# A change to a kernel

A Trainium2 kernel in raw Bass. Each change is traced through the code before it is run; then its result is given, and at the end why.

## The inputs

From the reference program:

~~~python
kernel_name = 'mk_perceiver_d2_seqx_r8_3d9806'
~~~

The reference program's inputs, by name, type and shape:

~~~text
x: float32 [32, 32, 128]
ctx_1024: float32 [32, 257, 128]
L0_attn_Wk: float32 [128, 128]
L0_attn_Wv: float32 [128, 128]
L0_attn_Wr: float32 [128, 128]
L0_attn_Wo: float32 [128, 128]
L0_attn_time_decay: float32 [128]
L0_attn_time_first: float32 [128]
L0_attn_time_mix_key: float32 [128]
L0_attn_time_mix_value: float32 [128]
L0_attn_time_mix_receptance: float32 [128]
L0_ffn_shared_up: float32 [512, 128]
L0_ffn_shared_gate: float32 [512, 128]
L0_ffn_shared_down: float32 [128, 512]
L0_ffn_routed_up: float32 [7, 512, 128]
L0_ffn_routed_gate: float32 [7, 512, 128]
L0_ffn_routed_down: float32 [7, 128, 512]
L0_ffn_router_w: float32 [7, 128]
L1_xattn_w1: float32 [128, 512]
L1_xattn_b1: float32 [512]
L1_xattn_w2: float32 [512, 128]
L1_xattn_b2: float32 [128]
L1_xattn_g1: float32 [128]
L1_xattn_beta1: float32 [128]
L1_xattn_g2: float32 [128]
L1_xattn_beta2: float32 [128]
L1_xattn_g3: float32 [128]
L1_xattn_beta3: float32 [128]
L1_attn_Wq: float32 [128, 128]
L1_attn_bq: float32 [128]
L1_attn_Wk: float32 [128, 128]
L1_attn_bk: float32 [128]
L1_attn_Wv: float32 [128, 128]
L1_attn_bv: float32 [128]
L1_attn_Wo: float32 [128, 128]
L1_attn_bo: float32 [128]
L1_attn_Whel: float32 [16, 64, 8]
L1_attn_bhel: float32 [16, 64]
L1_ffn_gate: float32 [128, 16]
L1_ffn_W1: float32 [16, 128, 256]
L1_ffn_b1: float32 [16, 256]
L1_ffn_W2: float32 [16, 256, 128]
L1_ffn_b2: float32 [16, 128]
~~~

## The kernel

This version passes the check below. Parts that the changes do not touch are left out, as marked.

~~~python
import math
from contextlib import ExitStack
import concourse.bass as bass
from concourse import mybir
F32 = mybir.dt.float32
F32R = mybir.dt.float32r
BF16 = mybir.dt.bfloat16
I32 = mybir.dt.int32
ALU = mybir.AluOpType
ACT = mybir.ActivationFunctionType
AX = mybir.AxisListType
P = 128
NSEQ, T, D = 32, 32, 128
NT = NSEQ * T // P
HT = NT // 2
HN = HT * P
SPT = P // T
SPH = SPT * HT
S = 257
EPS = 1e-5
NE0, FF0, TOP0 = 8, 512, 2
# ... lines 22 to 46 left out
def build(nc, d):
    with ExitStack() as ctx:
# ... lines 49 to 54 left out
        bank = [turn[k][:, :] for k in range(2)] + [pair[k][:, j, :] for k in range(3) for j in range(2)]
# ... lines 56 to 62 left out
        zerob = sb("zerob", [P, P], BF16)
        cq, ck = sb("cq", [P, 1]), sb("ck", [P, 1])
        X = sb("X", [P, NT, D])
# ... lines 66 to 85 left out
        yTh, yTl = sb("yTh", [P, NT * P], F32R), sb("yTl", [P, NT * P], F32R)
# ... lines 87 to 89 left out
        g3b = sb("g3b", [P, NT * P], BF16)
        wraw = sb("wraw", [P, W0C])
        wh = [sb(f"wh{k}", [P, W0C], F32R) for k in range(2)]
        wl = [sb(f"wl{k}", [P, W0C], F32R) for k in range(2)]
        xch = [sb(f"xch{k}", [P, HN], F32R) for k in range(2)]
        xcl = [sb(f"xcl{k}", [P, HN], F32R) for k in range(2)]
        ph = [sb(f"ph{k}", [P, HN], F32R) for k in range(2)]
        pl = [sb(f"pl{k}", [P, HN], F32R) for k in range(2)]
# ... lines 98 to 101 left out
        def mcol(name, k=0, n=None):
            a, w = MAT_AT[name]
            return mat[:, a + k:a + k + (w if n is None else n)]
# ... lines 105 to 108 left out
        def half(buf, h):
            return buf[:, h * HT:(h + 1) * HT, :].rearrange("p t h -> p (t h)")
        def yt(h):
            return YT[:, h * HN:(h + 1) * HN]
        def blk(ap, i):
            return ap[:, i * P:(i + 1) * P]
# ... lines 115 to 124 left out
        rw = lambda h: rexp(h, 0)
# ... lines 126 to 132 left out
        aslot = lambda k: arena[:, k * HN:(k + 1) * HN]
        rot = lambda n: aslot(n % 8)
        dot_q, dot_k = (lambda u: aslot(8 + u % 2)), (lambda u, k: aslot(10 + 2 * k + u % 2))
        rslot = lambda k: arena_r[:, k * HN:(k + 1) * HN]
# ... lines 137 to 142 left out
        vb_at = [Y2b[:, 0:HN], wraw[:, 0:HN], arena[:, 30 * HN:31 * HN], arena[:, 31 * HN:32 * HN],
                 Y2b[:, HN:2 * HN], wraw[:, HN:2 * HN], wraw[:, 2 * HN:3 * HN], slot(17)]
        vb = lambda t: vb_at[t]
        bias_at, ones = [ph[0], ph[1], pl[0]], pl[1]
        def hel_bias(k):
            r, c = (0, k) if k < 12 else (32, k - 12)
            return blk(bias_at[c // 4], c % 4), ones[:, 8 * r:8 * r + 256]
        def own_banks(rows):
            return pair[2][rows, :, :].rearrange("p j (i k t) -> p j i k t", i=2, k=2)[:, :, :, :, rows]
        def own_scores(u, p, rows):
            return sx(u)[rows, :].rearrange("p (i j k t) -> p j i k t", i=4, j=2, k=2)[:, :, 2 * p:2 * p + 2]
# ... lines 154 to 166 left out
        y_hi, y_lo = sem("y_hi"), sem("y_lo")
        c_scores, c_max, c_probs, c_key, c_ptr, c_pT, c_out, c_x = (
            sem("c_" + n) for n in ("scores", "max", "probs", "key", "ptr", "pT", "out", "x"))
        k_turned, k_seq, k_spread, k_key = (sem("k_" + n) for n in ("turned", "seq", "spread", "key"))
        r_decay = sem("r_decay")
        r_omt, r_w, r_kvr, r_er, r_arg, r_relu, r_exp, r_rw, r_out = (
# ... lines 173 to 179 stand in the diff
        h_e, h_eh, h_ec, h_hel, h_sq, h_n2, h_inv, h_norm, h_d, h_dq, h_dk, h_v, h_vb = (
            sem("h_" + n) for n in ("e", "eh", "ec", "hel", "sq", "n2", "inv", "norm", "d", "dq", "dk", "v", "vb"))
        h_s, h_sxa, h_sxd, h_sub, h_exp, h_sum, h_et, h_ets, h_pv, h_o, h_out, h_x = (
            sem("h_" + n) for n in ("s", "sxa", "sxd", "sub", "exp", "sum", "et", "ets", "pv", "o", "out", "x"))
        moe = [{n: sem(f"moe{k}_{n}") for n in (
            "wload", "whi", "wsplit", "gbc", "xcm", "xch", "xcp", "gate", "mm", "act", "mul", "hi", "prod", "down",
            "copied", "back", "x")} for k in range(2)]
        stored = sem("stored")
# ... lines 188 to 194 stand in the diff
        FREE0 = {"mul": 2, "prod": 4, "down": 2, "xcm": 2, "mm": 2 * NF0, "act": 1}
        FREE1 = {"mul": 2 * NF1, "prod": 4, "down": 4, "act": 4}
        SUMMED = [[len(s) * (n - 1) + at + 1 + free["down"] for at in last]
                  for s, n, last, free in ((STEPS0, NE0 // 2, LAST0, FREE0), (STEPS1, NE1 // 4, LAST1, FREE1))]
        WC = FF0
# ... lines 200 to 207 stand in the diff
            eng.nop(nofuse=True)
        block = ctx.enter_context(nc.Block())
        @block.sync
        def _(sp):
            xv = d["x"].rearrange("(t p) h -> p t h", p=P)
            sp.dma_start(X[:, :, :], xv).then_inc(x_loaded, 16)
            sp.dma_start(con[:, :], d["con"]).then_inc(con_loaded, 16)
            sp.dma_start(zlast[:, :], d["zlast"].rearrange("s t h -> s (t h)")).then_inc(zl_loaded, 16)
            for t in range(NT):
                sp.dma_start(zT[:, SPT * t:SPT * t + SPT, :], d["zT"][t]).then_inc(zT_loaded[t], 16)
                sp.dma_start(z[:, SPT * t:SPT * t + SPT, :, :], d["z"][t]).then_inc(z_loaded[t], 16)
# ... lines 219 to 224 stand in the diff
            for k, (w, cols, n) in enumerate(((d["w0"], W0C, NE0), (d["w1"], W1C, NE1 // 2))):
                m = moe[k]
                if k == 1:
# ... lines 228 to 234 stand in the diff
                        .then_inc(m["wload"], 16)
            ov = d["out"].rearrange("(t p) h -> p t h", p=P)
            for h in range(2):
                sp.wait_ge(moe[1]["x"], h + 1)
                sp.dma_start(ov[:, h * HT:(h + 1) * HT, :], X[:, h * HT:(h + 1) * HT, :]).then_inc(stored, 16)
            sp.wait_ge(stored, 32)
        @block.tensor
        def _(pe):
            turns = [0]
            def turn4(src):
# ... lines 245 to 249 left out
                for i in range(HT):
                    last = pe.transpose(blk(bank[n % 2], i), src(i), ident)
                last.then_inc(tr_done, 1)
                return n + 1
            def mm3(out, ah, al, bh, bl, start, stop):
                pe.matmul(out, ah, bh, start=start, stop=False)
                pe.matmul(out, ah, bl, start=False, stop=False)
                return pe.matmul(out, al, bh, start=False, stop=stop)
            def cross(call, between=None):
                def scores(t):
                    u = NT * call + t
# ... lines 261 to 268 left out
                def turn_probs(t):
                    u = NT * call + t
# ... lines 271 to 274 left out
                    for c in range(2):
                        last = pe.transpose(blk(b, c), blk(cprobs(t), c), ident)
                    last.then_inc(c_ptr, 1)
                def weigh(t):
                    u = NT * call + t
# ... lines 280 to 291 left out
                for t in range(NT + 1):
                    if t < NT:
                        turn_probs(t)
                    if between is not None:
# ... lines 296 to 300 left out
            def logits(name, ne, call, tiles):
                for t in tiles:
                    last = pe.matmul(LOGITS[call][:, t * NE1:t * NE1 + ne], blk(YT, t), mcol(name), start=True, stop=True)
                last.then_inc(m_logits, 1)
            def turn_gates(rows, call):
# ... lines 306 to 312 stand in the diff
                pe.wait_ge(m["copied"], h + 1)
                for i in range(HT):
                    last = pe.transpose(blk(BACK[h], i), blk(moe_copy(h), i), ident)
                last.then_inc(m["back"], 1)
# ... lines 317 to 369 stand in the diff
                def spread(i, q):
                    k, h, f = STEPS1[q % len(STEPS1)]
                    expert = 4 * i + q // (2 * NF1)
                    pe.wait_ge(m["mul"], len(STEPS1) * i + q - 2 * NF1 + NF1 + FREE1["mul"])
                    own_wait(pe)
                    pe.matmul(bank[h], selb[:, bass.ds(expert + (NE0 + 1), 1)].to_broadcast([P, P]),
                              g3b[:, h * HN:(h + 1) * HN], start=True, stop=True).then_inc(m["gbc"], 1)
                def up(i, q):
                    k, h, f = STEPS1[q % len(STEPS1)]
                    base = len(STEPS1) * i
                    cols = slice(h * HN, (h + 1) * HN)
                    if h == 0 and f == 0 and k % 2 == 0:
                        pe.wait_ge(m["wsplit"], WCH1 * (2 * i + q // (4 * NF1) + 1))
                    pe.wait_ge(m["act"], base + q - 3 + FREE1["act"])
                    a = slice((k % 2) * 2 * FF1 + f * P, (k % 2) * 2 * FF1 + (f + 1) * P)
                    mm3(UP1[q % 4], wh[k // 2][:, a], wl[k // 2][:, a], yTh[:, cols], yTl[:, cols], True, True)\
                        .then_inc(m["mm"], 1)
                def down(i, q, whole):
                    k, h, f = STEPS1[q]
                    pe.wait_ge(m["prod"], len(STEPS1) * i + q + 1 + FREE1["prod"])
                    c = slice((k % 2) * 2 * FF1 + FF1 + f * P, (k % 2) * 2 * FF1 + FF1 + (f + 1) * P)
                    mm3(acc[h], wh[k // 2][:, c], wl[k // 2][:, c], ph4[q % 4], pl4[q % 4], False, whole)\
                        .then_inc(m["down"], 1)
                pe.wait_ge(y_lo, 6)
                for q in range(3):
                    up(0, q)
                pe.wait_ge(m_shift, 2)
                for h in range(2):
                    pe.matmul(acc[h], zerob[:, :], g3b[:, h * HN:(h + 1) * HN], start=True, stop=False)
                turn_gates(3 * NE1, 1)
                for h in range(2):
                    pe.wait_ge(m_g3, 3 + h)
                    spread(0, 2 * h)
                for h in range(2):
                    pe.wait_ge(m_gf, h + 1)
                    pe.matmul(acc[h], mb2[:, :], g3f[:, h * HN:(h + 1) * HN], start=False, stop=False)
                def body(i, last):
                    for q in range(len(STEPS1)):
                        if not last or q + 3 < len(STEPS1):
                            if (q + 3) % NF1 == 0:
                                spread(i, q + 3)
                            up(i, q + 3)
                        down(i, q, last and q in LAST1)
                bodies(pe, NE1 // 4, body)
                for h in range(2):
                    turn_back(m, h)
            def spread_keys():
# ... lines 417 to 419 left out
                for h in range(2):
                    pe.matmul(bank[4 + h], seqT[:, :], zlast[:, h * HN:(h + 1) * HN], start=True, stop=True)\
# ... lines 422 to 442 left out
            mixed(1, 0)
            mixed(0, 2)
            pe.wait_ge(c_x, NT)
# ... lines 446 to 461 stand in the diff
                for i in range(HT):
                    y = blk(yt(h), i)
                    last = pe.matmul(blk(bank[2 + h], i), y, y, start=True, stop=True)
                last.then_inc(a_scores, 1)
            for h in range(2):
                n = turn4(lambda i: blk(sprob(h), i))
                pe.wait_ge(feat_ready, n)
                for i in range(HT):
                    last = pe.matmul(blk(bank[6 + h], i), blk(spT(h), i), Y[:, h * HT + i, :], start=True, stop=True)
# ... lines 471 to 480 left out
            for h in range(2):
# ... lines 482 to 484 left out
                for f in range(FFD // P):
# ... lines 486 to 490 left out
                    pe.matmul(bank[2 + u % 2], blk(mcol("dw1"), f), yt(h), start=True, stop=True).then_inc(f_h, 1)
                pe.wait_ge(f_relu, (h + 1) * (FFD // P))
                pe.wait_ge(c_pT, 2 * NT)
                for i in range(HT):
                    for f in range(FFD // P):
                        last = pe.matmul(blk(bank[4 + h], i), blk(hid(h), f * HT + i), blk(mcol("dw2"), f),
# ... lines 497 to 505 left out
            def dots(u, w):
                h, g = HEL[u]
                cols = slice(h * HN, (h + 1) * HN)
# ... lines 509 to 524 left out
                mm3(bank[w], blk(xch[w], g), blk(xcl[w], g), yTh[:, cols], yTl[:, cols], True, True).then_inc(h_d, 1)
            def rotate(u, w, j):
# ... lines 527 to 532 left out
                cols = slice((pr // 4) * 256, (pr // 4 + 1) * 256)
# ... lines 534 to 540 left out
            def score(u, p):
# ... lines 542 to 550 left out
                for i in range(2):
                    cols = slice((2 * p + i) * P, (2 * p + i + 1) * P)
                    for k in range(2):
                        for n, (a, b) in enumerate(((rot(4 * u + k), rot(4 * u + 2 + k)), (dot_q(u), dot_k(u, k)))):
                            for j in range(2):
                                rows = slice(64 * j, 64 * j + 64)
# ... lines 557 to 608 left out
            for u in range(len(HEL) + 2):
                if u % 4 == 0 and u < len(HEL):
                    pe.wait_ge(y_lo, 3 + u // 4)
# ... lines 612 to 631 left out
                if 2 <= u <= 5:
# ... lines 633 to 638 left out
                    else:
                        for t in (2 * (u - 4), 2 * (u - 4) + 1):
                            values(HT + t, blk(bank[0], t))
# ... lines 642 to 651 left out
            for h in range(2):
# ... lines 653 to 656 left out
                logits("gate", NE1, 1, range(h * HT, (h + 1) * HT))
            moe1()
        @block.scalar
        def _(act):
            count = {"turn": 0, "step": 0, "norm": 0}
            def step(ins):
                count["step"] += 1
                ins.then_inc(act_step, 1)
                act.wait_ge(act_step, count["step"])
            def copy_turned(dst):
# ... lines 667 to 669 left out
                act.activation(dst, bank[n % 2], ACT.Copy).then_inc(feat_ready, 1)
            def inverse_std(*halves):
                hs = slice(halves[0] * HT, (halves[-1] + 1) * HT)
                count["norm"] += 1
                act.wait_ge(n_var, count["norm"])
                step(act.activation(ry[:, hs], mv[:, hs, 1], ACT.Ln, bias=eps[:, :]))
                act.activation(ry[:, hs], ry[:, hs], ACT.Exp, scale=-0.5).then_inc(n_inv, 1)
            def round_turned(h):
# ... lines 678 to 683 stand in the diff
            act.wait_ge(eps_ready, 1)
            act.wait_ge(k_turned, 1)
            act.activation(seqT[:, :], bank[6][0:SPT, 0:P], ACT.Copy).then_inc(k_seq, 1)
            inverse_std(0, 1)
            act.preload_act_table(ACT.Gelu_apprx_tanh)
            for h in range(2):
                act.wait_ge(k_spread, h + 1)
                act.activation(half(zkey, h), bank[4 + h], ACT.Copy).then_inc(k_key, 1)
# ... lines 692 to 701 left out
            for g, (w, mix) in enumerate((("Wk", "tmk"), ("Wv", "tmv"), ("Wr", "tmr"))):
                act.activation(mix_w(0, g), mcol(w), ACT.Copy, scale=vcol(mix)).then_inc(r_w, 1)
                act.activation(mix_w(1, g), mcol(w), ACT.Copy, scale=omt[:, g:g + 1]).then_inc(r_w, 1)
# ... lines 705 to 710 stand in the diff
                act.wait_ge(r_relu, 2 * h + 1)
                act.activation(rexp(h, 0), rexp(h, 0), ACT.Relu, bias=step_bias[:, 0:1]).then_inc(r_relu, 1)
                act.activation(rexp(h, 1), rexp(h, 1), ACT.Exp, scale=-1.0).then_inc(r_exp, 1)
# ... lines 714 to 720 left out
                inverse_std(h)
                copy_turned(yt(h))
                round_turned(h)
# ... lines 724 to 748 stand in the diff
                    if 0 <= c < WCH0 and not (last and k == 1):
                        weights_hi(m, 2 * i + k + 1, (k + 1) % 2, c, 2 * NF0 * (2 * i + k) + FREE0["down"])
                    act.wait_ge(m["mul"], base + q + 1 + FREE0["mul"])
                    act.wait_ge(m["down"], base + q + FREE0["down"] - 1)
                    if last and q == len(STEPS0) - 1:
                        act.preload_act_table_set(LN_EXP)
                    act.activation(ph[q % 2][:, :], UP0[q % 4], ACT.Copy).then_inc(m["hi"], 1)
                    if last and q == len(STEPS0) - NF0:
                        copy_sum(m, 0)
# ... lines 758 to 768 stand in the diff
                copy_turned(yt(h))
            for h in range(2):
                act.wait_ge(a_masked, h + 1)
                for i in range(HT):
                    t = h * HT + i
                    last = act.activation(blk(sprob(h), i), blk(smask(h), i), ACT.Exp, bias=nmx[:, t:t + 1],
# ... lines 775 to 789 left out
            for h in range(2):
                copy_turned(yt(h))
                act.wait_ge(c_key, 2 * NT)
                for f in range(FFD // P):
                    u = h * (FFD // P) + f
                    act.wait_ge(f_h, u + 1)
                    act.activation(hid(h)[:, f * HN:(f + 1) * HN], bank[2 + u % 2], ACT.Relu,
# ... lines 797 to 799 left out
            def squares(m):
                if m >= 2:
                    act.wait_ge(h_n2, m - 1)
                for j in range(2):
                    n = 2 * m + j
                    act.wait_ge(h_hel, n + 1)
                    act.activation(sq(m)[:, j * HN:(j + 1) * HN], bank[2 + n % 4], ACT.Square).then_inc(h_sq, 1)
# ... lines 807 to 810 left out
            def extract(u, p):
# ... lines 812 to 814 left out
                for j in (2, 3):
                    rows = slice(T * j, T * j + T)
# ... lines 817 to 830 left out
            for u in range(len(HEL) + 2):
# ... lines 832 to 850 left out
                if u >= 2:
# ... lines 852 to 854 left out
                    act.activation(ets(u - 2), bank[0], ACT.Copy).then_inc(h_ets, 1)
# ... lines 856 to 874 left out
            act.sem_inc(m["act"], FREE1["act"])
# ... lines 876 to 880 left out
            def relu(i, q):
                base = len(STEPS1) * i
                m = moe[1]
                act.wait_ge(m["mm"], base + q + 1)
                act.wait_ge(m["mul"], base + q - 1 + FREE1["mul"])
# ... lines 886 to 890 left out
            def body1(i, last):
                m, base = moe[1], len(STEPS1) * i
                for q in range(len(STEPS1)):
                    act.wait_ge(m["mul"], base + q + 1 + FREE1["mul"])
                    act.wait_ge(m["down"], base + q - 3 + FREE1["down"])
                    act.activation(ph4[q % 4], UP1[q % 4], ACT.Copy).then_inc(m["hi"], 1)
# ... lines 897 to 900 left out
            for h in range(2):
                act.wait_ge(m_g3, 3 + h)
                c = slice(h * HN, (h + 1) * HN)
                act.activation(g3f[:, c], g3b[0:3 * NE1, c], ACT.Copy).then_inc(m_gf, 1)
            bodies(act, NE1 // 4, body1)
# ... lines 906 to 908 left out
        def _(pool):
            pool.memset(zerob[:, :], 0.0)
# ... lines 911 to 916 left out
            pool.memset(g3b[:, :], 0.0)
# ... lines 918 to 925 left out
            pool.sem_inc(const_ready, 1)
            def y_rest(h, n):
                pool.wait_ge(y_hi, n)
                c = slice(h * HN, (h + 1) * HN)
                pool.tensor_tensor(yTl[:, c], YT[:, c], yTh[:, c].bitcast(F32), ALU.subtract).then_inc(y_lo, 1)
            def weights_lo(m, nch, load, k):
                for c in range(nch):
                    cols = slice(c * WC, (c + 1) * WC)
                    pool.wait_ge(m["whi"], nch * load + c + 1)
                    pool.tensor_tensor(wl[k][:, cols], wraw[:, cols], wh[k][:, cols].bitcast(F32), ALU.subtract)\
                        .then_inc(m["wsplit"], 1)
            def pool_body0(i, last):
# ... lines 938 to 946 stand in the diff
            for b in bias_at:
                pool.memset(b[:, :].bitcast(F32), 0.0)
            pool.memset(ones[:, :].bitcast(F32), 0.0).then_inc(pool_step, 1)
# ... lines 950 to 953 left out
            parts = [(wh[0][:, :], wl[0][:, :], mcol("Whel", 0, W0C)),
                     (wh[1][:, 0:HN], wl[1][:, 0:HN], mcol("Whel", W0C, HN)),
                     (xch[0][:, :], xcl[0][:, :], mcol("WqD")), (xch[1][:, :], xcl[1][:, :], mcol("WkD"))]
# ... lines 957 to 962 left out
            def add_squares(m):
# ... lines 964 to 967 left out
                pool.tensor_tensor(n2(m).rearrange("p (j m) -> p j m", j=2), s4[:, :, 0], s4[:, :, 1], ALU.add)\
# ... lines 969 to 974 left out
            def split_pair(load, k, free):
                m = moe[1]
                pool.wait_ge(m["wload"], 16 * load + 16)
                if free is not None:
                    pool.wait_ge(m["down"], free)
                for c in range(WCH1):
                    cols = slice(c * WC, (c + 1) * WC)
                    own_wait(pool)
                    pool.tensor_copy(wh[k][:, cols], wraw[:, cols]).then_inc(m["whi"], 1)
                for c in range(WCH1):
                    cols = slice(c * WC, (c + 1) * WC)
                    pool.wait_ge(m["whi"], WCH1 * load + c + 1)
                    pool.tensor_tensor(wl[k][:, cols], wraw[:, cols], wh[k][:, cols].bitcast(F32), ALU.subtract)\
                        .then_inc(m["wsplit"], 1)
# ... lines 989 to 997 left out
        def _(dve):
            count = {"step": 0, "norm": 0}
            def step(ins):
                count["step"] += 1
                ins.then_inc(dve_step, 1)
                dve.wait_ge(dve_step, count["step"])
# ... lines 1004 to 1039 left out
            def cross(call, between=None):
                def top(t):
                    dve.wait_ge(c_scores, NT * call + t + 1)
# ... lines 1043 to 1045 left out
                def last_key(t):
# ... lines 1047 to 1051 left out
                    dve.scalar_tensor_tensor(v, zkey[:, t, :], weight, v, ALU.mult, ALU.add).then_inc(c_key, 1)
                def result(t):
                    dve.wait_ge(c_key, NT * call + t + 1)
                    dve.wait_ge(c_out, NT * call + t + 1)
                    o = bank[6 + t % 2]
                    if call == 0:
                        dve.tensor_tensor(X[:, t, :], o[:, 0:D], X[:, t, :], ALU.add).then_inc(c_x, 1)
                    else:
                        dve.scalar_tensor_tensor(Y2[:, t, :], o[:, 0:D], ssum[:, t:t + 1], Y2[:, t, :],
                                                 ALU.mult, ALU.add).then_inc(c_x, 1)
                if call == 1:
                    top(0)
                    top(1)
                for t in range(NT + 2):
                    if t < NT:
                        u = NT * call + t
# ... lines 1068 to 1074 left out
                    if between is not None:
                        between(t)
                    if call == 1 and t + 2 < NT:
                        top(t + 2)
                dve.wait_ge(c_x, (call + 1) * NT)
            def over_experts(v, ne):
                return v[:, :].rearrange("p (t a) -> p t a", a=1).to_broadcast([P, NT, ne])
            def softmax_router(ne, r0, call):
                dve.wait_ge(m_logits, 2 * call + 2)
                lg = LOGITS[call][:, 0:NT * NE1].rearrange("p (t e) -> p t e", e=NE1)[:, :, 0:ne]
                step(dve.tensor_reduce(gs1[:, :], lg, AX.X, ALU.max))
                dve.tensor_tensor(gq[:, :, 0:ne], lg, over_experts(gs1, ne), ALU.subtract).then_inc(m_shift, 1)
                dve.wait_ge(m_exp, call + 1)
                step(dve.tensor_reduce(gs1[:, :], gq[:, :, 0:ne], AX.X, ALU.add))
                step(dve.reciprocal(gs1[:, :], gs1[:, :]))
                step(dve.tensor_tensor(gp[:, :, r0:r0 + ne], gq[:, :, 0:ne], over_experts(gs1, ne), ALU.mult))
            def keep_top(k, ne, r0, rev):
# ... lines 1092 to 1094 left out
                for j in range(k):
                    step(dve.tensor_reduce(gs1[:, :], qv, AX.X, ALU.max))
                    step(dve.tensor_tensor(rv, qv, over_experts(gs1, ne), ALU.is_equal))
                    step(dve.tensor_tensor(rv, rv, order, ALU.mult))
                    step(dve.tensor_reduce(gs1[:, :], rv, AX.X, ALU.max))
                    step(dve.tensor_tensor(rv, rv, over_experts(gs1, ne), ALU.is_equal))
# ... lines 1101 to 1107 stand in the diff
                step(dve.tensor_tensor(r, g, p3[0], ALU.subtract))
# ... lines 1109 to 1117 stand in the diff
                dve.wait_ge(m["back"], h + 1)
                dve.tensor_tensor(half(X, h), BACK[h], half(X, h), ALU.add).then_inc(m["x"], 1)
            dve.wait_ge(x_loaded, 16)
            layernorm((0, 1), X, Y)
            dve.wait_ge(k_key, 2)
            var = [0, 0]
            def first_half(t):
                if t == 5:
                    dve.wait_ge(c_x, HT)
                    var[0] = statistics((0,), X)
                if t == NT:
                    normal((0,), X, Y, var[0])
            cross(0, first_half)
            var[1] = statistics((1,), X)
# ... lines 1132 to 1136 left out
            step(dve.tensor_tensor(step_bias[:, 0:1], tdn[:, :], vcol("tf"), ALU.add))
            dve.tensor_scalar(step_bias[:, 1:2], step_bias[:, 0:1], -1.0, None, ALU.mult)
            step(dve.tensor_scalar(tdt.rearrange("p (b t) -> p b t", t=T), newseq, tdn[:, :], None, ALU.add))
            normal((1,), X, Y, var[1])
            mx, num, den = (r[:, 1:HN + 1] for r in run)
            mxp, nump, denp = (r[:, 0:HN] for r in run)
            for h in range(2):
                K, past, kept = bank[2 + 3 * h], rexp(h, 0), rexp(h, 2)
                dve.wait_ge(r_kvr, 2 * h + 1)
                step(dve.tensor_tensor_scan(mx, tdt, K, NEG, ALU.add, ALU.max))
                step(dve.scalar_tensor_tensor(past, mxp, vcol("tf"), K, ALU.subtract, ALU.subtract))
                step(dve.tensor_scalar(kept, past, -FAR, None, ALU.max))
                dve.memset(first(past), NEG).then_inc(r_arg, 1)
# ... lines 1150 to 1156 stand in the diff
                V, kv, top = bank[3 + 3 * h], rmix(h, 0), rmix(h, 1)
                dve.wait_ge(r_kvr, 3 * h + 2)
                dve.wait_ge(r_exp, 3 * h + 2)
                step(dve.tensor_tensor(kv, E2S, V, ALU.mult))
                dve.tensor_tensor_scan(num, E1S, kv, 0.0, ALU.mult, ALU.add)
                dve.tensor_tensor_scan(den, E1S, E2S, 0.0, ALU.mult, ALU.add)
# ... lines 1163 to 1166 left out
                dve.tensor_tensor(later(top), later(nump), later(top), ALU.add)
                step(dve.tensor_tensor(later(E), later(denp), later(E), ALU.add))
                if h == 1:
                    normal((0,), X, Y, var[0])
                dve.wait_ge(r_er, h + 1)
                step(dve.scalar_tensor_tensor(mo, rmix(h, 2), 1.0, E, ALU.add, ALU.mult))
                step(dve.reciprocal(mo, mo))
                dve.tensor_tensor(rw(h), top, mo, ALU.mult).then_inc(r_rw, 1)
# ... lines 1175 to 1191 stand in the diff
            def input_lo(un, g):
# ... lines 1193 to 1200 stand in the diff
                dve.wait_ge(m["act"], base + q + 1 + FREE0["act"])
                dve.wait_ge(m["mm"], base + q + 1 + FREE0["mm"])
# ... lines 1203 to 1215 stand in the diff
                        gated(i, q + 1)
                    dve.wait_ge(m["hi"], len(STEPS0) * i + q + 1)
                    dve.tensor_tensor(pl[q % 2][:, :], UP0[q % 4], ph[q % 2][:, :].bitcast(F32), ALU.subtract)\
# ... lines 1219 to 1227 stand in the diff
                dve.wait_ge(m["x"], h + 1)
                normal((h,), X, Y, statistics((h,), X))
            for h in range(2):
                hs = slice(h * HT, (h + 1) * HT)
# ... lines 1232 to 1234 left out
                step(dve.tensor_tensor(s3, bank[2 + h].rearrange("p (t k) -> p t k", t=HT), causal, ALU.add))
                step(dve.tensor_reduce(nmx[:, hs], s3, AX.X, ALU.max))
                dve.tensor_scalar(nmx[:, hs], nmx[:, hs], -float(D) ** -0.5, None, ALU.mult).then_inc(a_masked, 1)
            for h in range(2):
                hs = slice(h * HT, (h + 1) * HT)
                dve.wait_ge(tok_ready, 9 + h)
                step(dve.reciprocal(ssum[:, hs], ssum[:, hs]))
            def attended(h):
                dve.wait_ge(a_out, h + 1)
                for i in range(HT):
                    t = h * HT + i
                    last = dve.scalar_tensor_tensor(Y2[:, t, :], blk(bank[6 + h], i), ssum[:, t:t + 1], Y[:, t, :],
                                                    ALU.mult, ALU.add)
# ... lines 1248 to 1264 left out
            def stage_bias():
                dve.wait_ge(bias_loaded, 16)
                dve.wait_ge(bias_zero, 2)
                for c, b in enumerate(bias_at):
                    raw = wraw[0:34, c * HN:(c + 1) * HN]
# ... lines 1270 to 1273 left out
            def decoder_sum(h):
# ... lines 1275 to 1281 left out
                dve.tensor_tensor(half(Y2, h), bank[4 + h], half(Y2, h), ALU.add).then_inc(f_sum, 1)
# ... lines 1283 to 1300 left out
            def mask_dot(u):
# ... lines 1302 to 1306 left out
                dve.tensor_scalar(dot_k(u, 1), bank[1], bias, ccol("maskB"), ALU.add, ALU.mult).then_inc(h_dk, 1)
            def extract(u, p):
# ... lines 1309 to 1311 left out
                for j in (0, 1):
                    rows = slice(T * j, T * j + T)
                    last = dve.tensor_copy(own_scores(u, p, rows), own_banks(rows))
                last.then_inc(h_sxd, 1)
            def normalise(m):
# ... lines 1317 to 1319 left out
                for j in range(2):
                    n = 2 * m + j
                    inv = n2(m)[:, j * 256:(j + 1) * 256].rearrange("p (b s) -> p b s", s=T // 2)
                    for c in range(2):
                        out = rot(n).rearrange("p (b c s) -> p c b s", c=2, s=T // 2)[:, c]
                        src = bank[2 + n % 4][:, c * 256:(c + 1) * 256].rearrange("p (b s) -> p b s", s=T // 2)
# ... lines 1326 to 1347 left out
            def result(u):
# ... lines 1349 to 1351 left out
                for j in range(SPT):
                    rows = slice(T * j, T * j + T)
                    inv = hsum(u)[rows, :].rearrange("p (i s a) -> p i s a", i=4, a=1).to_broadcast([T, HT, 4, HD])
                    src = bank[1][rows, :].rearrange("p (i b s x) -> p b i s x", i=4, b=4, s=4)[:, j]
# ... lines 1356 to 1358 left out
                if g == 3:
                    dve.wait_ge(h_o, u + 1)
                    v = Y[:, h * HT:(h + 1) * HT, :]
                    dve.tensor_tensor(v, v, along("bv"), ALU.add).then_inc(tok_ready, 1)
                    xv = X[:, h * HT:(h + 1) * HT, :]
                    step(dve.tensor_tensor(xv, xv, along("bo"), ALU.add))
            def add_out(h):
                dve.wait_ge(h_out, h + 1)
                dve.tensor_tensor(half(X, h), bank[1], half(X, h), ALU.add).then_inc(h_x, 1)
# ... lines 1368 to 1407 left out
            dve.sem_inc(m["mul"], FREE1["mul"])
            dve.sem_inc(m["prod"], FREE1["prod"])
# ... lines 1410 to 1417 left out
            def weigh(i, q):
# ... lines 1419 to 1423 left out
                dve.tensor_tensor(UP1[q % 4], act_out[q % 2], bank[h], ALU.mult).then_inc(m["mul"], 1)
            def body1(i, last):
                for q in range(len(STEPS1)):
# ... lines 1427 to 1429 left out
                    dve.tensor_tensor(pl4[q % 4], UP1[q % 4], ph4[q % 4].bitcast(F32), ALU.subtract)\
                        .then_inc(m["prod"], 1)
# ... lines 1432 to 1435 left out
def kernel(**inputs):
# ... lines 1437 to 1482 left out
    rows = {"g1": a["L1_xattn_g1"], "be1": a["L1_xattn_beta1"], "g2": a["L1_xattn_g2"], "be2": a["L1_xattn_beta2"],
# ... lines 1484 to 1506 left out
    gate = np.concatenate([a["L0_ffn_shared_gate"][None], a["L0_ffn_routed_gate"]])
    up = np.concatenate([a["L0_ffn_shared_up"][None], a["L0_ffn_routed_up"]])
    down = np.concatenate([a["L0_ffn_shared_down"][None], a["L0_ffn_routed_down"]])
    down = down.transpose(0, 2, 1).reshape(NE0, FF0 // P, P, D).transpose(0, 2, 1, 3).reshape(NE0, P, FF0)
# ... lines 1511 to 1529 left out
~~~

## The check

Each version is built for the chip and then run in the instruction-level simulator with its race detector on. The run must end, and the outputs must be finite and agree with the reference within bounds. A version can fail by a data race, a semaphore race, a deadlock, NaN or inf, wrong values, a read of memory that it has not written, or a refusal by the build. The simulator fills memory that was never written with NaN and refuses most reads of bytes that still belong to an earlier tile.

## Change 1, to the kernel above

~~~diff
--- before.py
+++ after.py
@@ -173,7 +173,8 @@
             sem("r_" + n) for n in ("omt", "w", "kvr", "er", "arg", "relu", "exp", "rw", "out"))
         m_logits, m_shift, m_exp, m_parts, m_gT, m_g3, m_gf = (
             sem("m_" + n) for n in ("logits", "shift", "exp", "parts", "gT", "g3", "gf"))
-        LOGITS, GATES_T = [bank[4], bank[6]], [bank[3:5], bank[0:2]]
+        LOGITS, MIXED_OUT = [bank[0], bank[6]], [bank[2], bank[6]]
+        GATES_T = [[bank[0].bitcast(BF16)[:, h * HN:(h + 1) * HN] for h in range(2)], [bank[h].bitcast(BF16) for h in range(2)]]
         a_scores, a_masked, a_out, a_y2 = (sem("a_" + n) for n in ("scores", "masked", "out", "y2"))
         f_h, f_relu, f_out, f_sum = (sem("f_" + n) for n in ("h", "relu", "out", "sum"))
         h_w, bias_loaded, h_bias, bias_zero = sem("h_w"), sem("bias_loaded"), sem("h_bias"), sem("bias_zero")
@@ -188,7 +189,7 @@
         NF0, NF1 = FF0 // P, FF1 // P
         STEPS0 = [(k, h, f) for k in range(2) for h in range(2) for f in range(NF0)]
         STEPS1 = [(k, h, f) for k in range(4) for h in range(2) for f in range(NF1)]
-        GBC0, GATE0, UP0 = bank[0], bank[2], [bank[1], bank[3], bank[4], bank[5]]
+        GBC0, GATE0, UP0 = bank[0], bank[2], [bank[3], bank[4], bank[5], bank[1]]
         UP1 = bank[2:6]
         BACK = [bank[0], bank[3]]
         LAST0, LAST1 = ((len(s) - n - 1, len(s) - 1) for s, n in ((STEPS0, NF0), (STEPS1, NF1)))
@@ -200,8 +201,10 @@
         WCH0, WCH1 = W0C // WC, W1C // WC
         ph4 = [b[:, 0:HN] for b in ph] + [b[:, W1C:W1C + HN] for b in wh]
         pl4 = [b[:, 0:HN] for b in pl] + [b[:, W1C:W1C + HN] for b in wl]
-        def bodies(eng, n, body):
-            with eng.Fori(0, n - 1) as i:
+        def bodies(eng, n, body, peeled=0):
+            for i in range(peeled):
+                body(i, False)
+            with eng.Fori(peeled, n - 1) as i:
                 body(i, False)
             body(n - 1, True)
         def own_wait(eng):
@@ -219,6 +222,7 @@
             sp.dma_start(vec[:, :], d["vec"]).then_inc(rw_loaded, 16)
             n = MAT_AT["dw1"][0]
             sp.dma_start(mat[:, 0:n], d["mat"][:, 0:n]).then_inc(rw_loaded, 16)
+            sp.dma_start(wraw[:, :], d["w0"][0]).then_inc(moe[0]["wload"], 16)
             sp.dma_start(mat[:, n:MAT_W], d["mat"][:, n:MAT_W]).then_inc(par_loaded, 16)
             sp.dma_start(row[:, :], d["row"].to_broadcast([P, ROW_W])).then_inc(par_loaded, 16)
             sp.dma_start(mb2[:, :], d["mb2"]).then_inc(par_loaded, 16)
@@ -228,7 +232,7 @@
                     sp.wait_ge(moe[0]["wsplit"], NE0 * WCH0)
                     sp.dma_start(wraw[0:34, :], d["hbias"]).then_inc(bias_loaded, 16)
                     sp.wait_ge(h_pv, len(HEL))
-                sp.dma_start(wraw[:, 0:cols], w[0]).then_inc(m["wload"], 16)
+                    sp.dma_start(wraw[:, 0:cols], w[0]).then_inc(m["wload"], 16)
                 with sp.Fori(1, n) as e:
                     sp.wait_ge(m["wsplit"], (WCH0, WCH1)[k] * e)
                     sp.dma_start(wraw[:, 0:cols], w[bass.ds(e, 1), :, :].rearrange("e p n -> p (e n)"))\
@@ -306,7 +310,7 @@
                 pe.wait_ge(m_parts, call + 1)
                 for h in range(2):
                     for i in range(HT):
-                        last = pe.transpose(blk(GATES_T[call][h].bitcast(BF16), i)[0:rows, :],
+                        last = pe.transpose(blk(GATES_T[call][h], i)[0:rows, :],
                                             parts_of(rows // 3)[:, h * HT + i, :], identb[:, :])
                     last.then_inc(m_gT, 1)
             def turn_back(m, h):
@@ -317,53 +321,75 @@
             acc = [bank[6], bank[7]]
             def moe0():
                 m = moe[0]
-                def spread(expert, un, g=None):
+                def spread(expert, un, g):
                     h = un % 2
                     if g is not None:
                         pe.wait_ge(m["xcp"], g)
                     own_wait(pe)
                     pe.matmul(GBC0, selb[:, bass.ds(expert, 1)].to_broadcast([P, P]),
                               g3b[:, h * HN:(h + 1) * HN], start=True, stop=True).then_inc(m["gbc"], 1)
+                def gate(i, q):
+                    k, h, f = STEPS0[q % len(STEPS0)]
+                    pe.wait_ge(m["act"], len(STEPS0) * i + q + FREE0["act"])
+                    a, cols = slice(f * P, (f + 1) * P), slice(h * HN, (h + 1) * HN)
+                    mm3(GATE0, wh[k][:, a], wl[k][:, a], yTh[:, cols], yTl[:, cols], True, True)\
+                        .then_inc(m["gate"], 1)
+                def value(q, xh, xl):
+                    k, h, f = STEPS0[q % len(STEPS0)]
+                    b = slice(FF0 + f * P, FF0 + (f + 1) * P)
+                    mm3(UP0[q % 4], wh[k][:, b], wl[k][:, b], xh, xl, True, True).then_inc(m["mm"], 1)
+                def shared_value(q):
+                    cols = slice(STEPS0[q][1] * HN, (STEPS0[q][1] + 1) * HN)
+                    value(q, yTh[:, cols], yTl[:, cols])
                 def up(i, q, last=False):
                     k, h, f = STEPS0[q % len(STEPS0)]
-                    expert = 2 * i + q // (2 * NF0)
+                    shared = isinstance(i, int) and i == 0 and q < 2 * NF0
+                    expert, un = 2 * i + q // (2 * NF0), q // NF0
                     if h == 0 and f == 0:
                         pe.wait_ge(m["wsplit"], WCH0 * (expert + 1))
-                    if f == 1 and not (last and q > len(STEPS0) - NF0):
-                        spread(2 * i + (q // NF0 + 1) // 2, q // NF0 + 1, 4 * i + q // NF0 + 1)
-                    pe.wait_ge(m["act"], len(STEPS0) * i + q + FREE0["act"])
-                    a, b = slice(f * P, (f + 1) * P), slice(FF0 + f * P, FF0 + (f + 1) * P)
-                    cols = slice(h * HN, (h + 1) * HN)
-                    mm3(GATE0, wh[k][:, a], wl[k][:, a], yTh[:, cols], yTl[:, cols], True, True)\
-                        .then_inc(m["gate"], 1)
+                    if f == 1 and not (last and q > len(STEPS0) - NF0) and not (shared and h == 0):
+                        spread(2 * i + (un + 1) // 2, un + 1, None if shared else 4 * i + un - 1)
+                    gate(i, q)
+                    if shared:
+                        shared_value(q)
+                        return
                     if f == 0:
-                        pe.wait_ge(m["xcp"], 4 * i + q // NF0 + 1)
-                    mm3(UP0[q % 4], wh[k][:, b], wl[k][:, b], xch[h][:, :], xcl[h][:, :], True, True)\
-                        .then_inc(m["mm"], 1)
+                        pe.wait_ge(m["xcp"], 4 * i + un - 1)
+                    value(q, xch[h][:, :], xcl[h][:, :])
                 def down(i, q, whole):
                     k, h, f = STEPS0[q]
+                    opens = isinstance(i, int) and i == 0 and q in (0, NF0)
                     pe.wait_ge(m["prod"], len(STEPS0) * i + q + 1 + FREE0["prod"])
                     c = slice(2 * FF0 + f * P, 2 * FF0 + (f + 1) * P)
-                    mm3(acc[h], wh[k][:, c], wl[k][:, c], ph[q % 2][:, :], pl[q % 2][:, :], False, whole)\
+                    mm3(acc[h], wh[k][:, c], wl[k][:, c], ph[q % 2][:, :], pl[q % 2][:, :], opens, whole)\
                         .then_inc(m["down"], 1)
-                pe.wait_ge(m_g3, 2)
-                pe.wait_ge(y_lo, 2)
-                for h in range(2):
-                    pe.matmul(acc[h], zerob[:, :], g3b[:, h * HN:(h + 1) * HN], start=True, stop=False)
-                spread(0, 0)
-                pe.sem_inc(m["mm"], FREE0["mm"])
-                pe.sem_inc(m["down"], FREE0["down"])
-                up(0, 0)
-                up(0, 1)
                 def body(i, last):
                     for q in range(len(STEPS0)):
-                        if not last or q + 2 < len(STEPS0):
+                        ready = 4 if isinstance(i, int) and i == 0 else 0
+                        if q + 3 == ready:
+                            gate(i, q + 3)
+                        elif q + 2 >= ready and (not last or q + 2 < len(STEPS0)):
                             up(i, q + 2, last)
                         down(i, q, last and q in LAST0)
                         if last and q == len(STEPS0) - 3:
                             turn_back(m, 0)
-                bodies(pe, NE0 // 2, body)
-                turn_back(m, 1)
+                def first_values():
+                    pe.sem_inc(m["mm"], FREE0["mm"])
+                    pe.sem_inc(m["down"], FREE0["down"])
+                    pe.wait_ge(m["wsplit"], WCH0)
+                    pe.wait_ge(y_lo, 1)
+                    for q in range(3):
+                        shared_value(q)
+                def first_gates():
+                    shared_value(3)
+                    for q in range(3):
+                        gate(0, q)
+                def main():
+                    pe.wait_ge(m_g3, 2)
+                    pe.wait_ge(y_lo, 2)
+                    bodies(pe, NE0 // 2, body, 1)
+                    turn_back(m, 1)
+                return first_values, first_gates, main
             def moe1():
                 m = moe[1]
                 pe.sem_inc(m["down"], FREE1["down"])
@@ -446,16 +472,20 @@
             mixed(1, 1)
             mixed(1, 2)
             pe.wait_ge(const_ready, 1)
+            first_values, first_gates, main = moe0()
             for h in range(2):
                 pe.wait_ge(r_rw, h + 1)
                 for i in range(HT):
-                    last = pe.matmul(blk(bank[2 + h], i), blk(rw(h), i), mcol("Wo"), start=True, stop=True)
+                    last = pe.matmul(blk(MIXED_OUT[h], i), blk(rw(h), i), mcol("Wo"), start=True, stop=True)
                 last.then_inc(r_out, 1)
+                if h == 1:
+                    first_values()
                 n = turn4(lambda i: Y[:, h * HT + i, :])
                 pe.wait_ge(feat_ready, n)
                 logits("router", NE0 - 1, 0, range(h * HT, (h + 1) * HT))
+            first_gates()
             turn_gates(3 * NE0, 0)
-            moe0()
+            main()
             for h in range(2):
                 n = turn4(lambda i: Y[:, h * HT + i, :])
                 pe.wait_ge(feat_ready, n)
@@ -678,6 +708,12 @@
                 act.wait_ge(feat_ready, count["turn"])
                 c = slice(h * HN, (h + 1) * HN)
                 act.activation(yTh[:, c], YT[:, c], ACT.Copy).then_inc(y_hi, 1)
+            def weights_hi(m, load, k, c, free):
+                act.wait_ge(m["wload"], 16 * load + 16)
+                if free is not None:
+                    act.wait_ge(m["down"], free)
+                cols = slice(c * WC, (c + 1) * WC)
+                act.activation(wh[k][:, cols], wraw[:, cols], ACT.Copy).then_inc(m["whi"], 1)
             scale = float(D) ** -0.5
             LN_EXP = "natural_log_exp_and_others"
             act.preload_act_table_set(LN_EXP)
@@ -705,6 +741,8 @@
             copy_turned(yt(0))
             inverse_std(1)
             copy_turned(yt(1))
+            for c in range(WCH0):
+                weights_hi(moe[0], 0, 0, c, None)
             for h in range(2):
                 act.wait_ge(r_arg, 2 * h + 1)
                 act.activation(rexp(h, 1), rexp(h, 0), ACT.Relu, scale=-1.0, bias=step_bias[:, 1:2]).then_inc(r_relu, 1)
@@ -724,25 +762,27 @@
             act.wait_ge(const_ready, 1)
             act.wait_ge(m_shift, 1)
             act.activation(gq[:, :, 0:NE0 - 1], gq[:, :, 0:NE0 - 1], ACT.Exp).then_inc(m_exp, 1)
-            def weights_hi(m, load, k, c, free):
-                act.wait_ge(m["wload"], 16 * load + 16)
-                if free is not None:
-                    act.wait_ge(m["down"], free)
-                cols = slice(c * WC, (c + 1) * WC)
-                act.activation(wh[k][:, cols], wraw[:, cols], ACT.Copy).then_inc(m["whi"], 1)
             def copy_sum(m, h):
                 act.wait_ge(m["down"], SUMMED[m is moe[1]][h])
                 act.activation(moe_copy(h), bank[6 + h], ACT.Copy).then_inc(m["copied"], 1)
             def body0(i, last):
                 m, base = moe[0], len(STEPS0) * i
-                for q in range(len(STEPS0)):
-                    k, h, f = STEPS0[q]
+                peeled = isinstance(i, int) and i == 0
+                def silu(q):
                     act.wait_ge(m["gate"], base + q + 1)
                     act.wait_ge(m["mul"], base + q + FREE0["mul"] - 1)
                     act.activation(act_out[q % 2], GATE0, ACT.Silu).then_inc(m["act"], 1)
+                if peeled:
+                    silu(0)
+                for q in range(len(STEPS0)):
+                    k, h, f = STEPS0[q]
+                    if not peeled:
+                        silu(q)
+                    elif q + 1 < len(STEPS0):
+                        silu(q + 1)
                     un = q // NF0
-                    if f == 1 and not (last and un == 3):
-                        act.wait_ge(m["xcm"], 4 * i + un + 2 + FREE0["xcm"])
+                    if f == 1 and not (last and un == 3) and not (peeled and un == 0):
+                        act.wait_ge(m["xcm"], 4 * i + un + FREE0["xcm"])
                         act.wait_ge(m["mm"], NF0 * (4 * i + un) + FREE0["mm"])
                         act.activation(xch[(un + 1) % 2][:, :], GBC0, ACT.Copy).then_inc(m["xch"], 1)
                     c = q % (2 * NF0) - 2
@@ -758,11 +798,7 @@
             m = moe[0]
             act.sem_inc(m["act"], FREE0["act"])
             act.preload_act_table(ACT.Silu)
-            for c in range(WCH0):
-                weights_hi(m, 0, 0, c, None)
-            act.wait_ge(m["xcm"], 1 + FREE0["xcm"])
-            act.activation(xch[0][:, :], GBC0, ACT.Copy).then_inc(m["xch"], 1)
-            bodies(act, NE0 // 2, body0)
+            bodies(act, NE0 // 2, body0, 1)
             copy_sum(m, 1)
             for h in range(2):
                 inverse_std(h)
@@ -938,9 +974,9 @@
                 weights_lo(moe[0], WCH0, 2 * i + 1, 1)
                 if not last:
                     weights_lo(moe[0], WCH0, 2 * i + 2, 0)
+            weights_lo(moe[0], WCH0, 0, 0)
             for h in range(2):
                 y_rest(h, h + 1)
-            weights_lo(moe[0], WCH0, 0, 0)
             bodies(pool, NE0 // 2, pool_body0)
             pool.wait_ge(moe[0]["down"], SUMMED[0][1])
             pool.wait_ge(tok_ready, 8)
@@ -1101,7 +1137,7 @@
                     step(dve.scalar_tensor_tensor(qv, rv, -2.0, qv, ALU.mult, ALU.add))
                 step(dve.scalar_tensor_tensor(pv, qv, 0.0, pv, ALU.is_lt, ALU.mult))
                 step(dve.tensor_reduce(gs1[:, :], pv, AX.X, ALU.add))
-            def routing_parts(w, call):
+            def routing_parts(w, call, meanwhile=None):
                 p3 = [parts_of(w)[:, :, a * w:(a + 1) * w] for a in range(3)]
                 r, g = gr[:, :, 0:w], gp[:, :, 0:w]
                 step(dve.tensor_copy(p3[0], g))
@@ -1109,9 +1145,11 @@
                 step(dve.tensor_copy(p3[1], r))
                 step(dve.tensor_tensor(r, r, p3[1], ALU.subtract))
                 dve.tensor_copy(p3[2], r).then_inc(m_parts, 1)
+                if meanwhile is not None:
+                    meanwhile()
                 for h in range(2):
                     dve.wait_ge(m_gT, 2 * call + h + 1)
-                    src = GATES_T[call][h].bitcast(BF16)[0:3 * w, 0:HN]
+                    src = GATES_T[call][h][0:3 * w, 0:HN]
                     c = slice(h * HN, (h + 1) * HN)
                     dve.tensor_copy(g3b[0:3 * w, c], src).then_inc(m_g3, 1)
             def add_experts(m, h):
@@ -1150,7 +1188,7 @@
                 dve.memset(first(kept), 0.0).then_inc(r_arg, 1)
             def out_projected(h):
                 dve.wait_ge(r_out, h + 1)
-                step(dve.tensor_tensor(half(X, h), bank[2 + h], half(X, h), ALU.add))
+                step(dve.tensor_tensor(half(X, h), MIXED_OUT[h], half(X, h), ALU.add))
                 var[h] = statistics((h,), X)
             for h in range(2):
                 E2S, E1S, E = (rexp(h, k) for k in range(3))
@@ -1175,17 +1213,16 @@
             out_projected(1)
             normal((1,), X, Y, var[1])
             dve.wait_ge(const_ready, 1)
+            m = moe[0]
+            dve.sem_inc(m["mul"], FREE0["mul"])
+            dve.sem_inc(m["prod"], FREE0["prod"])
+            dve.sem_inc(m["xcm"], FREE0["xcm"])
             softmax_router(NE0 - 1, 1, 0)
             keep_top(TOP0, NE0 - 1, 1, "rev0")
             step(dve.tensor_scalar(gs1[:, :], gs1[:, :], 1e-9, None, ALU.add))
             step(dve.reciprocal(gs1[:, :], gs1[:, :]))
             step(dve.tensor_tensor(gp[:, :, 1:NE0], gp[:, :, 1:NE0], over_experts(gs1, NE0 - 1), ALU.mult))
             step(dve.memset(gp[:, :, 0:1], 1.0))
-            routing_parts(NE0, 0)
-            m = moe[0]
-            dve.sem_inc(m["mul"], FREE0["mul"])
-            dve.sem_inc(m["prod"], FREE0["prod"])
-            dve.sem_inc(m["xcm"], FREE0["xcm"])
             def scale_input(un, g):
                 dve.wait_ge(m["gbc"], g + 1)
                 dve.tensor_tensor(GBC0, GBC0, yt(un % 2), ALU.mult).then_inc(m["xcm"], 1)
@@ -1193,8 +1230,6 @@
                 dve.wait_ge(m["xch"], g + 1)
                 dve.tensor_tensor(xcl[un % 2][:, :], GBC0, xch[un % 2][:, :].bitcast(F32), ALU.subtract)\
                     .then_inc(m["xcp"], 1)
-            scale_input(0, 0)
-            input_lo(0, 0)
             def gated(i, q):
                 base = len(STEPS0) * i
                 up = UP0[q % 4]
@@ -1203,13 +1238,15 @@
                 dve.tensor_tensor(up, act_out[q % 2], up, ALU.mult).then_inc(m["mul"], 1)
             def next_input(i, q, last):
                 f, un = q % NF0, q // NF0 + 1
-                if last and un >= 4 or f > 1:
+                peeled = isinstance(i, int) and i == 0
+                if last and un >= 4 or f > 1 or peeled and un < 2:
                     return
                 if f == 0:
-                    dve.wait_ge(m["xcp"], 4 * i + un)
-                    scale_input(un, 4 * i + un)
+                    if not (peeled and un == 2):
+                        dve.wait_ge(m["xcp"], 4 * i + un - 2)
+                    scale_input(un, 4 * i + un - 2)
                 else:
-                    input_lo(un, 4 * i + un)
+                    input_lo(un, 4 * i + un - 2)
             def body0(i, last):
                 for q in range(len(STEPS0)):
                     if not last or q + 1 < len(STEPS0):
@@ -1219,9 +1256,8 @@
                         .then_inc(m["prod"], 1)
                     if not last or q + 1 < len(STEPS0):
                         next_input(i, q + 1, last)
-            gated(0, 0)
-            next_input(0, 0, False)
-            bodies(dve, NE0 // 2, body0)
+            routing_parts(NE0, 0, lambda: gated(0, 0))
+            bodies(dve, NE0 // 2, body0, 1)
             var = [0, 0]
             for h in range(2):
                 add_experts(m, h)
~~~

### Trace

**Step 1. Hunks in order.**
- Names: `LOGITS[0]` moves from bank 4 to bank 0. `MIXED_OUT` becomes banks 2 and 6. `GATES_T[0]` becomes two bf16 halves of bank 0.
- `UP0` becomes banks 3, 4, 5, 1.
- `bodies` gains `peeled`, whose trips run with a Python integer `i`.
- Sync: the first load of `wraw` for `moe[0]` is issued earlier; the shared line now runs only for k = 1.
- Tensor: `turn_gates` indexes the new `GATES_T`. `moe0` splits into `gate`, `value`, `shared_value`, `up`, `first_values`, `first_gates`, `main`, and the opening zero matmuls go. The router phase calls the new parts.
- Scalar: `weights_hi` moves up; `body0` runs `silu` one step ahead in the peeled trip; the first `xch` copy goes.
- Pool: `weights_lo` now precedes `y_rest`.
- Vector: `routing_parts` takes `meanwhile`; the `sem_inc` lines move up; `next_input` counts inputs from `un - 2`; the trip is peeled.

**Step 2. Early weights.** `wload` still gets one 16 for load 0, then the loop from 1, so its counts hold. Pool waits for `whi`, and PE waits `wsplit >= WCH0`.

**Step 3. Banks before the experts.** Does `first_values` overwrite live K, V or R data? It writes banks 3, 4 and 5 after `pe.wait_ge(r_rw, h + 1)` with h = 1. DVE's reads of K (bank 5) and of V (banks 3, 6) come before `r_rw`, and `dve.wait_ge(r_er, h + 1)` also precedes it. `MIXED_OUT[1]`, bank 6, held V of half 1 and is covered by the same wait. Bank 1 gets `shared_value(3)` after the second `pe.wait_ge(feat_ready, n)`. With turns issued in pairs, the first router turn takes bank 0 and the second bank 1, so the logits in bank 0 are not overwritten by the second turn. The total of earlier turns is partly in lines left out.

**Step 4. Gates in one bank.** `turn_gates` does four transposes into the first half of bank 0, increments `m_gT`, then writes the second half of the same bank. DVE waits `m_gT` of 1 and copies the first half. Nothing orders that read with the second four transposes. The bytes differ, but bank and quadrant agree, and the Trainium skill's PSUM page says a TensorE write and a VectorE read of one bank × quadrant collide even at disjoint columns. DVE first runs `meanwhile`, that is `gated(0, 0)`, after incrementing `m_parts`. This one 512-column operation starts at about the time the eight transposes start, so the overlap in time may well not occur. It is a possible conflict, and remains open.

**Step 5. Counts of the shifted inputs.** In the peeled trip DVE's `next_input` at q = 4 gives `scale_input(2, 0)`, raising `xcm` to 3. ACT at q = 5 (un = 1) waits for 1 + 2 = 3. `input_lo(2, 0)` waits for `xch` 1, and PE at q = 8 waits `xcp` for 0 + 2 - 1 = 1. For i = 1, un = 0, PE waits for 3, and the third input is the one spread at q = 13. These agree. The accumulators are opened by `opens` at q = 0 and q = NF0, one per bank, which replaces the zero matmuls.

**Step 6. Which gates does PE issue in the peeled trip?** FF0 = 512 gives NF0 = 4 and 16 steps. `first_gates` runs `shared_value(3)` and then `gate(0, q)` for q = 0, 1, 2. `bodies(pe, NE0 // 2, body, 1)` calls `body(0, False)`, so `ready` is 4.
- q = 0: `q + 3 == ready` is 3 == 4, false; `q + 2 >= ready` is 2 >= 4, false. Only `down(0, 0)` runs.
- q = 1: 4 == 4, so `gate(i, q + 3)` is `gate(0, 4)`.
- q = 2: 5 == 4 is false and 4 >= 4 is true, so `up(0, 4)` runs, which calls `gate(0, 4)` again.

No call issues `gate(0, 3)`, and step 4 is issued twice. Is this only a wrong value, or a stop?

**Step 7. Semaphore values at that point.** `act` starts from the scalar engine's `sem_inc` of 1, and each `silu` adds one.
- `gate(0, 0)` waits for act 1, `gate(0, 1)` for 2, `gate(0, 2)` for 3; `gate` reaches 3 after them.
- ACT: `silu(0)` needs gate 1 and mul 1; `silu(1)` needs gate 2 and mul 2. DVE's initial increment gives mul 2. `act` is 3.
- DVE: `gated(0, 0)` needs act 2 and mm 9; mm is 8 + 4 = 12. mul becomes 3.
- ACT q = 0 copies `ph[0]` (mul 3, down 1) and raises `hi` to 1.
- DVE q = 0: `gated(0, 1)` needs act 3 and mm 10, then `pl[0]` raises prod to 5.
- PE `down(0, 0)` needs prod 0 + 0 + 1 + 4 = 5 and goes.
- ACT q = 1: `silu(2)` needs gate 3 and mul 3; act becomes 4.
- PE q = 1: `gate(0, 4)` waits act >= 0 + 4 + 1 = 5, which only `silu(3)` can supply.
- ACT q = 2: `silu(3)` waits `m["gate"]` >= 4, and gate stands at 3.

PE cannot go past its wait, and ACT cannot go past its own. No other engine increments `gate` or `act` for `moe[0]`. DVE then stops at `gated(0, 3)`, which needs act 5, and Pool and sync wait behind them.

**Step 8. Can anything release it?** PE's next matmuls stand behind the blocked wait in its own stream. The second `gate(0, 4)`, inside `up(0, 4)`, comes later still. ACT reaches no other source of `act`. The cycle holds on every schedule.

**Step 9. Weighing.** The shared bank of step 4 is met slightly earlier, but depends on whether DVE's read overlaps the second four transposes, or on whether the detector flags unordered accesses to disjoint bytes of one bank. The missing `gate(0, 3)` is certain: PE waits for the fifth `act` and ACT for the fourth `gate`. The forecast is a hang in the peeled first trip of the first expert layer, with the bank 0 conflict as the lesser alternative.

Verdict before the run: it deadlocks (chance of passing: 3 in 100).

### Result

The version failed with a data race.

~~~text
PsumBankConflict: PSUM bank conflict (core 0): DVE READ(turn0) and the earlier PE WRITE(turn0) both use PSUM bank 0, partitions 0-31, and nothing orders them: the earlier instruction is PE instruction #196 and engine DVE is only synchronized with PE instructions through #192.
Prior Instruction I-395 :  PE Matmult out=[dt.bfloat16@turn0_set+896:[[1024, 24], [1, 128]]] in=[dt.bfloat16@identb_set:[[128, 128], [1, 128]], dt.bfloat16@gpart_set+168:[[384, 128], [1, 24]]] start_tensor_calc=True stop_tensor_calc=True is_transpose=True tile_size=(128, 32) tile_position=(0, 0)  update:S[m_gT]++1
Current Instruction I-4637 : DVE TensorCopy wait:S[m_gT]>=1 out=[dt.bfloat16@g3b_set:[[1024, 24], [1, 512]]] in=[dt.bfloat16@turn0_set:[[1024, 24], [1, 512]]]  update:S[m_g3]++1
~~~

## Trying a fix

Step 4 found it: the TensorCopy I-4637 waits only for `m_gT` 1, PE #192, while I-395, PE #196, ends the second half's transposes in bank 0. The copy must wait for both groups. Step 6's missing `gate(0, 3)` would hang next, so its test is mended too.

~~~diff
--- before.py
+++ after.py
@@ -367,5 +367,5 @@
                     for q in range(len(STEPS0)):
                         ready = 4 if isinstance(i, int) and i == 0 else 0
-                        if q + 3 == ready:
+                        if q + 3 < ready:
                             gate(i, q + 3)
                         elif q + 2 >= ready and (not last or q + 2 < len(STEPS0)):
@@ -1149,5 +1149,5 @@
                     meanwhile()
                 for h in range(2):
-                    dve.wait_ge(m_gT, 2 * call + h + 1)
+                    dve.wait_ge(m_gT, 2 * call + 2)
                     src = GATES_T[call][h][0:3 * w, 0:HN]
                     c = slice(h * HN, (h + 1) * HN)
~~~

`turn_gates` issues all eight transposes without waiting for DVE, so a wait for both groups always ends and orders both copies, in the second call as well. With `<`, q = 0 issues `gate(0, 3)`, q = 1 issues none and q = 2 issues `up(0, 4)`, so `gate` reaches 4 and `act` reaches 5. The later counts agree when recounted. The risk is a fault in the expert loop that the first message hid. Chance of passing: 86 in 100.

The patched version passed the check.

The run confirms that both hunks together pass; neither was tested alone, and the patched version was not run on a chip. The bank 0 fault is cured, but `2 * call + 2` over-orders call 1, whose halves have banks 0 and 1: its first copy can no longer overlap the second transposes. The forecast's "without waiting for DVE" holds only after `pe.wait_ge(m_parts, call + 1)`; DVE raises `m_parts` before its own wait on `m_gT`, so that wait still ends. The statement that the copy "must wait for both groups" is too strong: a PE wait for the first copy before the second four transposes would also order the pair.

## Why change 1 failed

The deciding rule, in the message and in the Trainium skill's PSUM page, is that order has to hold per bank × quadrant; disjoint columns do not help. Before the change `bank[3:5]` gave each half its own bank, so a count of 1 was enough.

The skill page makes a simultaneous access a real error on a chip, with wrong reads. Whether the two would overlap there is not run.

The trace in hindsight. Step 4 found the pair, and then left it open because `gated(0, 0)` might separate the accesses in time. Step 9 kept that doubt and ranked the hang above it. Elapsed time is not an order: the waits inside `gated(0, 0)` are on `act` and `mm`, and the counts they need rest on PE work issued before the transposes. The check runs a race detector, so the missing order was enough.

The printed order also shows which fault comes first. `turn_gates(3 * NE0, 0)` precedes `main()`, which holds the peeled body, and `main()` waits for `m_g3` of 2, so this copy has to run before the hang can be reached. Step 9's forecast that the run would end in a hang was therefore wrong.

The second fault in steps 6 to 8 recounts correctly, but no run reached that hang.

To carry over. When a change brings accesses of two engines into one PSUM bank and quadrant, check that each such pair is ordered, one way or the other, even where the columns are disjoint; a reader's wait for the writes to its own columns is not enough. An unrelated instruction that delays the reader does not order it.
